# A change to a kernel

A Trainium2 kernel in raw Bass. Each change is traced through the code before it is run; then its result is given, and at the end why.

## The inputs

The reference program's inputs, by name, type and shape:

~~~text
L0_attn_hidden_states: float32 [1, 4096, 256]
L0_attn_Wq: float32 [256, 256]
L0_attn_bq: float32 [256]
L0_attn_Wk: float32 [256, 256]
L0_attn_bk: float32 [256]
L0_attn_Wv: float32 [256, 256]
L0_attn_bv: float32 [256]
L0_attn_Wo: float32 [256, 256]
L0_attn_bo: float32 [256]
L0_attn_rel_W: float32 [3, 512]
L0_attn_rel_b: float32 [3]
L0_attn_logical_bias: float32 [16, 3]
L0_attn_gate_W: float32 [16, 256]
L0_attn_gate_b: float32 [16]
L0_ffn_Wg: float32 [256, 8]
L0_ffn_W1: float32 [8, 256, 1024]
L0_ffn_b1: float32 [8, 1024]
L0_ffn_W2: float32 [8, 1024, 256]
L0_ffn_b2: float32 [8, 256]
~~~

## The kernel

This version passes the check below. Parts that the changes do not touch are left out, as marked.

~~~python
from contextlib import ExitStack
import concourse.bass as bass
from concourse import mybir
F32 = mybir.dt.float32
F16 = mybir.dt.float16
U32 = mybir.dt.uint32
I32 = mybir.dt.int32
ALU = mybir.AluOpType
ACT = mybir.ActivationFunctionType
AX = mybir.AxisListType
P = 128
S, D, H, HD = 4096, 256, 16, 16
NT = S // P
KC = D // P
PAIRS = H // 2
# ... lines 16 to 19 left out
SPU = 2 * JU // P
STEPS = 2 * NT
VW = HD + 1
VPAD = H * VW + 15
# ... lines 24 to 31 left out
EPS = 1e-5
# ... lines 33 to 51 left out
def identity_into(nc, pool, t, zeroed, made):
    nc.gpsimd.memset(t, 0.0).then_inc(zeroed, 1)
    pool.wait_ge(zeroed, 1)
    nc.gpsimd.affine_select(out=t, in_=t, compare_op=ALU.not_equal, fill=1.0, base=0,
                            pattern=[[-1, P]], channel_multiplier=1).then_inc(made, 1)
def project_inputs(nc, kst, vp, hidden, wqT, bq, wkT, bk, wvT, bv, relT, rel_b, lbT, gwT, gate_b,
                   q_dram, c_dram, const_dram, dj_dram):
    with ExitStack() as ctx:
        def sb(name, shape, dt=F32):
            return ctx.enter_context(nc.sbuf_tensor("a_" + name, shape, dt))
        def sem(name):
            return ctx.enter_context(nc.semaphore("a_" + name))
        ps = ctx.enter_context(nc.psum_tensor("a_ps", [P, 8, 512], F32))
        x_room = sb("x_room", [P, NT * D])
        x = x_room[:, :].rearrange("p (t d) -> p t d", t=NT)
# ... lines 67 to 73 stand in the diff
        ident = sb("ident", [P, P])
        wq = sb("wq", [P, 2, KC, D])
        wv = sb("wv", [P, KC, D])
        rel = sb("rel", [P, 2, KC, 3])
        gw = sb("gw", [P, KC, H + 4])
        wdj = sb("wdj", [P, KC, 3])
        bqk = sb("bqk", [P, 4])
        bvb = sb("bvb", [P, D])
        gb = sb("gb", [P, H + 4])
        rb = sb("rb", [P, 3])
        lb = sb("lb", [P, 3, H])
        lbd = sb("lbd", [P, 2, H])
        mb = sb("mb", [P, H])
        qk32 = sb("qk32", [P, 2, 512])
        g = sb("g", [P, NT, H + 4])
        gate = sb("gate", [P, NT, H])
        consts = sb("consts", [P, NT, H + 4])
# ... lines 91 to 98 stand in the diff
        qk_split = sem("qk_split")
        dj_out = [sem("dj_out0"), sem("dj_out1")]
        ez_done, consts_done, c_done = sem("ez_done"), sem("consts_done"), sem("c_done")
        stored, k_filled, g_ready = sem("stored"), sem("k_filled"), sem("g_ready")
        kinds = ([("T", j) for j in range(16)] + [("G", j) for j in range(2)]
                 + [("QK", j) for j in range(32)] + [("DJ", j) for j in range(8)]
                 + [("V", j) for j in range(16)])
        jobs = ["act" if k == "T" and j % 2 or k in ("QK", "DJ") else "dve" for k, j in kinds]
        freed = {"act": act_job, "dve": dve_job}
        first_qk = next(n for n, (k, _) in enumerate(kinds) if k == "QK")
        last_t = 16
        N_W = 14
        block = ctx.enter_context(nc.Block())
        def act_before(n):
            return sum(1 for e in jobs[:n] if e == "act")
        def dve_before(n):
            return sum(1 for e in jobs[:n] if e == "dve")
        @block.sync
# ... lines 117 to 123 stand in the diff
                             (rel[:, 0], relT.rearrange("(two c p) k -> two p c k", p=P, two=2)[0]),
                             (rel[:, 1], relT.rearrange("(two c p) k -> two p c k", p=P, two=2)[1]),
                             (gw[:, :, 0:H], gwT.rearrange("(c p) n -> p c n", p=P)),
                             (bqk[:, 0:2], bq.rearrange("(c p) -> p c", p=P)),
                             (bqk[:, 2:4], bk.rearrange("(c p) -> p c", p=P)),
                             (bvb[:, :], bv.partition_broadcast(P)),
                             (gb[:, 0:H], gate_b.partition_broadcast(P)),
                             (rb[:, :], rel_b.partition_broadcast(P)),
                             (lb[:, 0, :], lbT[0].partition_broadcast(P)),
                             (lb[:, 1, :], lbT[1].partition_broadcast(P)),
                             (lb[:, 2, :], lbT[2].partition_broadcast(P))):
                sp.dma_start(dst, src, allow_slow_non_contiguous=True).then_inc(w_in, 16)
            sp.wait_ge(zero_made, 1)
# ... lines 137 to 142 stand in the diff
                    for ab in range(2):
                        r = 32 * pp + 16 * ab
                        pair = 4 * (m % 2) + pp
                        for row, part in ((0, "hi"), (16, "hi" if m < 2 else "lo"), (48, "lo" if m < 2 else "hi")):
                            src = part_hi[r:r + 16, m % 2, :] if part == "hi" else part_lo[r:r + 16, m, :]
                            if m < 2:
                                sp.dma_start(q_dram[:, ab, row:row + 16, pair, :].rearrange("x r t -> r x t"),
                                             src.rearrange("r (x t) -> r x t", t=P)).then_inc(stored, 16)
                            else:
                                sp.dma_start(kst[64 * ab + row:64 * ab + row + 16, pair, :], src).then_inc(k_filled, 16)
            first_dj = next(n for n, (k, _) in enumerate(kinds) if k == "DJ")
            for j in range(8):
                sp.wait_ge(act_job, act_before(first_dj + j) + 1)
# ... lines 156 to 173 stand in the diff
            def link(ins):
# ... lines 175 to 215 stand in the diff
                    nc.vector.tensor_tensor(part_lo[:, m, cols], qk32[:, j % 2, :], part_hi[:, m % 2, cols],
                                            ALU.subtract).then_inc(qk_split, 1)
                if jobs[n] != "dve":
                    continue
                dve.wait_ge(pe_job, n + 1)
# ... lines 221 to 226 stand in the diff
                                                      ps[:, n % 8, t * D:t * D + D].rearrange("p (h w) -> p h w", w=HD),
                                                      bvb[:, :].rearrange("p (h w) -> p h w", w=HD), ALU.add)
                    ins.then_inc(dve_job, 1)
                if kind == "G":
                    w = NT // 2 * (H + 4)
                    ins = nc.vector.tensor_tensor(g[:, j * 16:j * 16 + 16, :],
# ... lines 233 to 258 stand in the diff
                if kind == "T":
                    nc.scalar.copy(xnT[:, j % 2, (j // 2) * 512:(j // 2) * 512 + 512], ps[:, n % 8, :]).then_inc(act_job, 1)
                if kind == "DJ":
                    if j == 0:
                        act.wait_ge(qk_split, 64)
                    if j >= 2:
                        act.wait_ge(dj_out[j % 2], 16 * (j // 2))
                    nc.scalar.copy(qk32[0:3, j % 2, :], ps[0:3, n % 8, :]).then_inc(act_job, 1)
                if kind == "QK":
                    if j >= 2:
                        act.wait_ge(qk_split, 2 * (j - 1))
# ... lines 270 to 282 stand in the diff
                    pe.wait_ge(freed[own[0]], own[1])
                if kind == "T":
                    c, tb = j % 2, j // 2
                    pe.wait_ge(xn_done, 4 * tb + 4)
# ... lines 287 to 292 stand in the diff
                    for t in range(16):
                        tile = 16 * j + t
                        for c in range(KC):
                            ins = pe.matmul(ps[:, n % 8, t * (H + 4):(t + 1) * (H + 4)], xnT[:, c, tile * P:tile * P + P],
                                            gw[:, c, :], start=(c == 0), stop=(c == KC - 1))
                if kind == "QK":
                    m, tb = j // 8, j % 8
                    for c in range(KC):
                        ins = pe.matmul(ps[:, n % 8, :], wq[:, m // 2, c, (m % 2) * P:(m % 2) * P + P],
                                        xnT[:, c, tb * 512:tb * 512 + 512], start=(c == 0), stop=(c == KC - 1))
                if kind == "DJ":
                    for c in range(KC):
                        ins = pe.matmul(ps[0:3, n % 8, :], wdj[:, c, :], xnT[:, c, j * 512:j * 512 + 512],
# ... lines 306 to 313 left out
def attend(nc, kst, vp, dj_dram, q_dram, c_dram, const_dram, r_dram, m_dram, att_dram):
    with ExitStack() as ctx:
        def sb(name, shape, dt=F32):
            return ctx.enter_context(nc.sbuf_tensor("b_" + name, shape, dt))
        def sem(name):
            return ctx.enter_context(nc.semaphore("b_" + name))
# ... lines 320 to 341 left out
        att = sb("att", [P, H, HD])
        names = ("zeroed", "ident_made", "eye_made", "dj_in", "q_zeroed", "att_zeroed",
# ... lines 344 to 348 left out
        s = {n: sem(n) for n in names}
        block = ctx.enter_context(nc.Block())
        def r_stored(eng, x, u, k):
            if u >= 0:
                eng.wait_ge(s[f"r_out{k}{u % 2}"], 32 * (UNITS // 2 * x + u // 2 + 1))
            elif not (isinstance(x, int) and x == 0):
# ... lines 355 to 361 left out
        def sp_consts(sp, x, par):
            sp.dma_start(cval[:, par].rearrange("r b h -> r (b h)"),
                         c_dram[bass.ds(x, 1)].rearrange("o a k (i b) h -> (o a k i) (b h)", b=NB)).then_inc(s[f"cval_in{par}"], 16)
            sp.dma_start(const[:, par], const_dram[bass.ds(x, 1)].rearrange("o p n -> (o p) n")).then_inc(s[f"const_in{par}"], 16)
        def sp_write_r(sp, x, u):
            for k in range(2):
                sp.wait_ge(s["lo_ready"], 16 * x + 2 * u + k + 1)
                waited(sp)
                for part, t in ((0, rhi), (1, rlo)):
                    sp.dma_start(r_dram[bass.ds(x, 1), u, part, k].rearrange("o i j -> (o i) j"), t[:, k]).then_inc(
# ... lines 372 to 391 left out
        def _(sp):
# ... lines 393 to 405 left out
            def chunk(c, par, nth, last):
                more = not last and not (isinstance(c, int) and c + 2 >= NT)
                if more:
                    sp_consts(sp, c + 2, par)
                for u in range(UNITS):
                    if u + 1 < UNITS:
                        if u > 0:
                            sp.wait_ge(s["scores_ready"], STEPS * c + SPU * u)
                        sp_read_r(sp, c, u + 1, UNITS // 2 * (c + 1) + (0 if last else len(range((u + 1) % 2, u, 2))))
                    else:
                        sp.wait_ge(s["att_out"], 16 * c + 16)
                        sp.sem_inc(s["att_free"], 1)
                        if not last:
                            sp.wait_ge(s["scores_ready"], STEPS * c + SPU * u)
                            sp_read_r(sp, c + 1, 0, UNITS // 2 * (c + 2))
                    if not last:
# ... lines 422 to 424 left out
                if more:
                    sp.wait_ge(s["scores_ready"], STEPS * c + STEPS)
# ... lines 427 to 434 left out
        def pool_c(pool, x, par, nth):
            pool.wait_ge(s[f"cval_in{par}"], 16 * nth)
            if not (isinstance(x, int) and x < 2):
                pool.wait_ge(s["scores_ready"], STEPS * (x - 1))
            for half in range(2):
                nc.gpsimd.tensor_tensor(cm[:, par, half],
                                        cval[:, par, :, HH * half:HH * half + HH].unsqueeze(3).broadcast_to([ROWS, NB, HH, BI]),
                                        eye[:, :].unsqueeze(1).unsqueeze(1).broadcast_to([ROWS, NB, HH, BI]),
                                        ALU.mult).then_inc(s["c_made"], 1)
        def pool_r(pool, x):
            for u in range(UNITS):
                for k in range(2):
                    g = 16 * x + 2 * u + k
                    pool.wait_ge(s["e_ready"], 2 * g + 2)
                    nc.gpsimd.tensor_tensor(ex[:, k, 0], ex[:, k, 0], ex[:, k, 1], ALU.add).then_inc(s["sum_ready"], 1)
                    pool.wait_ge(s["hi_ready"], g + 1)
                    nc.gpsimd.tensor_tensor(rlo[:, k], ex[:, k, 0], rhi[:, k], ALU.subtract).then_inc(s["lo_ready"], 1)
        @block.gpsimd
        def _(pool):
            identity_into(nc, pool, ident[:, :], s["zeroed"], s["ident_made"])
# ... lines 455 to 465 left out
            def chunk(c, par, nth, last):
                if not last:
                    pool_r(pool, c + 1)
                if not last and not (isinstance(c, int) and c + 2 >= NT):
                    pool_c(pool, c + 2, par, nth + 1)
            in_chunks(pool, chunk)
        def act_r_exp(act, x, u, k):
            act.wait_ge(s["d_ready"], 2 * (16 * x + 2 * u + k) + 2)
            for n, sign in enumerate(((1.0, 1.0), (-1.0, 1.0))[k]):
                nc.scalar.activation(ex[:, k, n], ex[:, k, n], ACT.Exp, scale=sign).then_inc(s["e_ready"], 1)
        def act_r_inv(act, x, u, k):
# ... lines 477 to 480 left out
            nc.scalar.activation(ex[:, k, 0], ex[:, k, 0], ACT.Exp, scale=-1.0).then_inc(s["r_ready"], 1)
        @block.scalar
        def _(act):
# ... lines 484 to 486 left out
                    act_r_exp(act, 0, u, k)
                    act_r_inv(act, 0, u, k)
            def chunk(c, par, nth, last):
                for m in range(STEPS):
                    act.wait_ge(s["scores_ready"], STEPS * c + m + 1)
                    if m >= 2:
                        act.wait_ge(s["pv_done"], STEPS * c + m - 1)
                    nc.scalar.activation(pr[:, m % 2, :], sc[:, m % 2].rearrange("p a b -> p (a b)"),
# ... lines 495 to 501 stand in the diff
            in_chunks(act, chunk)
        def dve_max(dve, x, n):
            dve.wait_ge(s["mx_ready"], MXN * x + n + 1)
            nc.vector.tensor_reduce(mxp[:, n // MXU, n % MXU:n % MXU + 1], mx[:, n % 2, :], AX.X, ALU.max).then_inc(s["mx_used"], 1)
        def dve_r_diff(dve, x, par, nth, u, k):
            g = 16 * x + 2 * u + k
            if u == 0 and k == 0:
                dve.wait_ge(s[f"const_in{par}"], 16 * nth)
# ... lines 510 to 512 left out
            for n, (d, b, limit, op) in enumerate((((0, 0, EXP_MAX, ALU.min), (1, 1, EXP_MAX, ALU.min)),
                                                   ((0, 0, -EXP_MAX, ALU.max), (2, 3, EXP_MAX, ALU.min)))[k]):
                nc.vector.tensor_scalar(ex[:, k, n], dj[:, d, cols], const[:, par, b:b + 1], limit, ALU.add,
# ... lines 516 to 521 left out
        def dve_m(dve, x, par):
# ... lines 523 to 525 left out
            nc.vector.scalar_tensor_tensor(out=mrow[:, :], in0=mrow[:, :], scalar=-1.0, in1=const[:, par, 4:4 + H],
                                           op0=ALU.mult, op1=ALU.subtract).then_inc(s["m_neg"], 1)
# ... lines 528 to 534 left out
            nc.vector.tensor_tensor(mT[:, :], mT[:, :], mparts[:, 0], ALU.subtract).then_inc(s["m_step"], 1)
# ... lines 536 to 538 left out
            nc.vector.tensor_tensor(mT[:, :], mT[:, :], mparts[:, 1], ALU.subtract).then_inc(s["m_step"], 1)
# ... lines 540 to 542 left out
        def dve_out(dve, c):
            dve.wait_ge(s["pv_done"], STEPS * c + STEPS)
# ... lines 545 to 547 left out
            nc.vector.reciprocal(rl[:, :], t[:, :, HD]).then_inc(s["att_step"], 1)
            dve.wait_ge(s["att_step"], c + 1)
            dve.wait_ge(s["att_free"], c + 1)
            nc.vector.tensor_tensor(att[:, :, :], t[:, :, 0:HD], rl[:, :].unsqueeze(2).broadcast_to([P, H, HD]),
                                    ALU.mult).then_inc(s["att_made"], 1)
        @block.vector
        def _(dve):
            dve.wait_ge(s["dj_in"], 48)
            for m in range(STEPS):
                u, k, at = m // SPU, m % SPU // 4, m % 4
                if at == 0:
# ... lines 559 to 561 left out
                if at == 3:
                    dve_r_hi(dve, 0, u, k)
            dve_m(dve, 0, 0)
            def chunk(c, par, nth, last):
                for m in range(STEPS):
                    if last:
                        break
                    u, k, at = m // SPU, m % SPU // 4, m % 4
                    if at == 0:
# ... lines 571 to 573 left out
                    if at == 3:
# ... lines 575 to 579 left out
        def pe_scores(pe, c, par, m, between=lambda: None):
            jt, half = m // 2, m % 2
            if m == 0:
                pe.wait_ge(s["m_in"], 32 * c + 32)
                pe.wait_ge(s["c_made"], 2 * c + 2)
            if m % SPU == 0:
                u = m // SPU
                pe.wait_ge(s[f"r_in{u % 2}"], 32 * (UNITS // 2 * c + u // 2 + 1))
            if m >= 2:
                pe.wait_ge(s["p_ready"], STEPS * c + m - 1)
            u, j0 = m // SPU, jt % 4 * P
            for p in range(4):
                pair = 4 * half + p
                pe.matmul(sc[:, half, p // 2, (p % 2) * 256:(p % 2) * 256 + 256], kst[:, pair, jt * P:jt * P + P],
                          qm[:, par, pair].rearrange("r a t -> r (a t)"), start=(p % 2 == 0), stop=False,
                          skip_group_check=True)
            between()
            for b in range(NB):
                for bank in range(2):
                    out = sc[:, half, bank, :].rearrange("p (h i b) -> p h i b", h=4, b=NB)[:, :, :, b]
                    ins = pe.matmul(out, rst[:, u % 2, b, j0:j0 + P], cm[:, par, half, b, 4 * bank:4 * bank + 4, :],
                                    start=False, stop=(b == NB - 1), skip_group_check=True)
            ins.then_inc(s["scores_ready"], 1)
        def pe_max(pe, x, par, n):
# ... lines 604 to 606 left out
            pe.matmul(mx[:, n % 2, :], qm[:, par, head // 2, head % 2, :], kst[:, head // 2, j0:j0 + 512],
                      start=True, stop=True).then_inc(s["mx_ready"], 1)
        def pe_pv(pe, c, m):
            jt, half = m // 2, m % 2
            pe.wait_ge(s["p_ready"], STEPS * c + m + 1)
            for k in range(HH):
                h = HH * half + k
                ins = pe.matmul(acc[32 * (h % 4):32 * (h % 4) + 32, h // 4, :], vp[:, jt, VW * h:VW * h + 32],
                                pr[:, half, k * P:k * P + P], start=(m == 0 and k < 4), stop=(jt == NT - 1),
                                skip_group_check=True)
            ins.then_inc(s["pv_done"], 1)
        def pe_m(pe, x):
            pe.wait_ge(s["m_neg"], x + 1)
            pe.transpose(tail[0:H, 0, :], mrow[:, :], ident[:, :]).then_inc(s["m_turned"], 1)
        @block.tensor
        def _(pe):
            pe.wait_ge(s["ident_made"], 1)
            pe.wait_ge(s["q_in"], 32)
            for n in range(MXN):
# ... lines 626 to 631 stand in the diff
                    def max_unit():
                        if units:
# ... lines 634 to 648 stand in the diff
                ins.then_inc(s["o_turned"], 1)
            in_chunks(pe, chunk)
def experts(nc, hidden, woT, bo, wg, w1, b1, w2, b2, att_dram, xs_dram, ys_dram, out):
    with ExitStack() as ctx:
        def sb(name, shape, dt=F32):
            return ctx.enter_context(nc.sbuf_tensor("c_" + name, shape, dt))
        def sem(name):
            return ctx.enter_context(nc.semaphore("c_" + name))
        ps = ctx.enter_context(nc.psum_tensor("c_ps", [P, 8, 512], F32))
# ... lines 658 to 668 left out
        earlier = sb("earlier", [P, P])
        ones = sb("ones", [P, P])
        zeros = sb("zeros", [P, D])
        stats = sb("stats", [P, NT, 6])
        mv = sb("mv", [P, NT, 2])
        std = sb("std", [P, NT])
        rstd = sb("rstd", [P, NT])
# ... lines 676 to 709 left out
        names = ("w_in", "zeroed", "ident_made", "iota_made", "consts", "ones_made", "tri_made", "dve_step", "bias_added",
                 "var_done", "std_done", "xn_done", "pe_job", "act_job", "dve_job", "top_done", "diff_made", "exp_done",
                 "mask_made", "ranks_done", "pos_made", "blk_made", "zero_out", "xs_out", "x_turned", "x_hi", "x_lo",
                 "w1_hi", "w1_lo", "w2_hi", "w2_lo", "up_done", "relu_done", "h_split", "down_done", "y_done",
                 "added", "stored")
        s = {n: sem(n) for n in names}
        for q in range(4):
            s[f"a_in{q}"] = sem(f"a_in{q}")
            s[f"h_in{q}"] = sem(f"h_in{q}")
        for par in range(2):
            for n in ("w1_in", "w2_in", "x_in", "y_out"):
                s[f"{n}{par}"] = sem(f"{n}{par}")
        for g in range(GROUPS):
            s[f"picked_in{g}"] = sem(f"picked_in{g}")
# ... lines 724 to 726 left out
        freed = {"act": s["act_job"], "dve": s["dve_job"]}
        start = {k: next(n for n, (kk, _) in enumerate(kinds) if kk == k) for k, _ in kinds}
        def before(eng, n):
            return sum(1 for e in jobs[:n] if e == eng)
        N_W = 3
        block = ctx.enter_context(nc.Block())
        def fetch_first(sp, b):
# ... lines 734 to 741 left out
            sp.dma_start(xb[:, par].rearrange("p t d -> p (t d)"),
                         xs_dram[b * TB:b * TB + TB].rearrange("(p t) d -> p (t d)", t=BT)).then_inc(s[f"x_in{par}"], 16)
# ... lines 744 to 746 left out
        def fetch_second(sp, b):
# ... lines 748 to 754 left out
            sp.dma_start(b2b[:, b % 4], b2[bass.ds(e, 1)].broadcast_to([P, D])).then_inc(s[f"w2_in{par}"], 16)
# ... lines 756 to 760 left out
        def _(sp):
            for dst, src in ((wo[:, :, :], woT.rearrange("(c p) n -> p c n", p=P)),
                             (wgs[:, :, :], wg.rearrange("(c p) n -> p c n", p=P)),
                             (bob[:, :], bo.partition_broadcast(P))):
                sp.dma_start(dst, src).then_inc(s["w_in"], 16)
            for q in range(4):
                t = slice(8 * q, 8 * q + 8)
                sp.dma_start(a[:, t, :], att_dram.rearrange("t p d -> p t d")[:, t, :]).then_inc(s[f"a_in{q}"], 16)
                sp.dma_start(x1[:, t, :], hidden.rearrange("o (t p) d -> p (o t) d", p=P)[:, t, :]).then_inc(s[f"h_in{q}"], 16)
            sp.wait_ge(s["zeroed"], 1)
            for b in range(NBLK):
                sp.dma_start(xs_dram[b * TB:b * TB + TB].rearrange("(p t) d -> p t d", t=BT),
                             zeros[:, :].unsqueeze(1).broadcast_to([P, BT, D])).then_inc(s["zero_out"], 16)
# ... lines 774 to 782 left out
            for g in range(GROUPS):
                t = slice(g * GT, g * GT + GT)
                sp.wait_ge(s["added"], TOP * GT * (g + 1))
                sp.dma_start(out.rearrange("o (t p) d -> p (o t) d", p=P)[:, t, :], x1[:, t, :]).then_inc(s["stored"], 16)
            sp.wait_ge(s["stored"], 16 * GROUPS)
        def split_lo(pool, b, raw, parts, hi, lo):
            pool.wait_ge(s[hi], b + 1)
            nc.gpsimd.tensor_tensor(parts[:, b % 2, 1].rearrange("p a b -> p (a b)"), raw[:, :],
                                    parts[:, b % 2, 0].rearrange("p a b -> p (a b)"), ALU.subtract).then_inc(s[lo], 1)
        @block.gpsimd
        def _(pool):
            nc.gpsimd.memset(zeros[:, :], 0.0).then_inc(s["zeroed"], 1)
            nc.gpsimd.memset(ident[:, :], 0.0).then_inc(s["consts"], 1)
            nc.gpsimd.memset(ones[:, :], 1.0).then_inc(s["ones_made"], 1)
            for n in range(2):
                nc.gpsimd.memset(upto[n][:, 0:PAD, :], 0.0).then_inc(s["ones_made"], 1)
            nc.gpsimd.iota(iota_i[:, :], pattern=[[1, NBLK]], base=0, channel_multiplier=0).then_inc(s["iota_made"], 1)
            pool.wait_ge(s["consts"], 1)
            nc.gpsimd.affine_select(out=ident[:, :], in_=ident[:, :], compare_op=ALU.not_equal, fill=1.0, base=0,
                                    pattern=[[-1, P]], channel_multiplier=1).then_inc(s["ident_made"], 1)
            pool.wait_ge(s["ones_made"], 3)
            nc.gpsimd.affine_select(out=earlier[:, :], in_=ones[:, :], compare_op=ALU.is_gt, fill=0.0, base=0,
                                    pattern=[[1, P]], channel_multiplier=-1).then_inc(s["tri_made"], 1)
            pool.wait_ge(s["w_in"], 16 * N_W)
            for t in range(0, NT, 4):
                if t % 8 == 0:
                    pool.wait_ge(s[f"h_in{t // 8}"], 16)
                nc.gpsimd.tensor_tensor(x1[:, t:t + 4, :], x1[:, t:t + 4, :],
                                        bob[:, :].unsqueeze(1).broadcast_to([P, 4, D]), ALU.add).then_inc(s["bias_added"], 1)
            pool.wait_ge(s["pos_made"], 1)
            pool.wait_ge(s["xn_done"], NT)
# ... lines 814 to 833 left out
        def choose(dve, link):
# ... lines 835 to 837 left out
            nc.vector.tensor_tensor(diff[:, :], top[:, :, 1], top[:, :, 0], ALU.subtract).then_inc(s["diff_made"], 1)
# ... lines 839 to 841 left out
            link(nc.vector.tensor_copy(iota_f[:, :], iota_i[:, :]))
            dve.wait_ge(s["top_done"], 2 * NT)
            link(nc.vector.tensor_copy(topf[:, :, :], topi[:, :, 0:TOP]))
            experts_b = iota_f[:, 0:E].unsqueeze(1).broadcast_to([P, NT, E])
            for r in range(TOP):
                ins = nc.vector.tensor_tensor(chosen[:, r], experts_b, topf[:, :, r:r + 1].broadcast_to([P, NT, E]), ALU.is_equal)
                link(ins)
            nc.vector.tensor_tensor(mask[:, :, :], chosen[:, 0], chosen[:, 1], ALU.add).then_inc(s["mask_made"], 1)
            dve.wait_ge(s["exp_done"], 1)
            link(nc.vector.tensor_scalar(diff[:, :], e_diff[:, :], 1.0, None, ALU.add))
            link(nc.vector.reciprocal(pw[:, 0], diff[:, :]))
            link(nc.vector.tensor_tensor(pw[:, 1], e_diff[:, :], pw[:, 0], ALU.mult))
            link(nc.vector.tensor_scalar(steps8[:, :], iota_f[:, 0:8], float(TB), None, ALU.mult))
            link(nc.vector.tensor_tensor(below[:, :, :], iota_f[:, 0:E].unsqueeze(2).broadcast_to([P, E, E]),
                                         iota_f[:, 0:E].unsqueeze(1).broadcast_to([P, E, E]), ALU.is_gt))
# ... lines 857 to 859 left out
            link(nc.vector.tensor_copy(upto[0][:, PAD:, :], totals))
            src, k = 0, 1
            while k < NT:
                link(nc.vector.tensor_tensor(upto[1 - src][:, PAD:, :], upto[src][:, PAD:, :],
                                             upto[src][:, PAD - k:PAD + NT - k, :], ALU.add))
                src, k = 1 - src, 2 * k
            summed = upto[src]
            link(nc.vector.tensor_tensor(cmp[:, :, :], summed[:, PAD + NT - 1, :].unsqueeze(2).broadcast_to([P, E, 8]),
                                         steps8[:, :].unsqueeze(1).broadcast_to([P, E, 8]), ALU.is_gt))
            link(nc.vector.tensor_reduce(nblk[:, :], cmp[:, :, :], AX.X, ALU.add))
            link(nc.vector.tensor_tensor(below[:, :, :], below[:, :, :],
                                         nblk[:, :].unsqueeze(1).broadcast_to([P, E, E]), ALU.mult))
            link(nc.vector.tensor_reduce(first_blk[:, :], below[:, :, :], AX.X, ALU.add))
            link(nc.vector.tensor_tensor(slot[:, :, :], summed[:, PAD - 1:PAD + NT - 1, :], within, ALU.add))
            link(nc.vector.scalar_tensor_tensor(out=slot[:, :, :], in0=first_blk[:, :].unsqueeze(1).broadcast_to([P, NT, E]),
                                                scalar=float(TB), in1=slot[:, :, :], op0=ALU.mult, op1=ALU.add))
            for r in range(TOP):
                link(nc.vector.tensor_tensor(slot_r[:, r], chosen[:, r], slot[:, :, :], ALU.mult))
            for r in range(TOP):
                link(nc.vector.tensor_reduce(pos_f[:, r], slot_r[:, r], AX.X, ALU.add))
            nc.vector.tensor_copy(pos[:, :, :], pos_f[:, :, :]).then_inc(s["pos_made"], 1)
            link(nc.vector.tensor_tensor(blk_cmp[:, :, :], iota_f[0:1, :].unsqueeze(2).broadcast_to([1, NBLK, E]),
                                         first_blk[0:1, :].unsqueeze(1).broadcast_to([1, NBLK, E]), ALU.is_ge))
            link(nc.vector.tensor_reduce(blk_f[:, :], blk_cmp[:, :, :], AX.X, ALU.add))
            link(nc.vector.tensor_scalar(blk_f[:, :], blk_f[:, :], -1.0, None, ALU.add))
            nc.vector.tensor_copy(blk_e[:, :], blk_f[:, :]).then_inc(s["blk_made"], 1)
        def split_x(dve, b):
            for c in range(KC):
                dve.wait_ge(s["x_hi"], KC * b + c + 1)
                nc.vector.tensor_tensor(xT[:, b % 2, 1, c], ps[:, 6 + c, :], xT[:, b % 2, 0, c],
                                        ALU.subtract).then_inc(s["x_lo"], 1)
        @block.vector
        def _(dve):
            chain = [0]
            def link(ins):
                chain[0] += 1
                ins.then_inc(s["dve_step"], 1)
                dve.wait_ge(s["dve_step"], chain[0])
            def layer_stats(j):
                for t in (2 * j, 2 * j + 1):
                    nc.vector.bn_stats(stats[:, t], x1[:, t]).then_inc(s["dve_step"], 1)
                    chain[0] += 1
            for n, (kind, j) in enumerate(kinds):
                if n == start["XT"]:
                    dve.wait_ge(s["dve_job"], before("dve", n))
                    layer_stats(15)
                    dve.wait_ge(s["dve_step"], chain[0])
                    for t in range(NT):
                        nc.vector.bn_aggr(mv[:, t], stats[:, t]).then_inc(s["dve_step"], 1)
                        chain[0] += 1
                    dve.wait_ge(s["dve_step"], chain[0])
                    nc.vector.tensor_scalar(rstd[:, :], mv[:, :, 1], EPS, None, ALU.add).then_inc(s["var_done"], 1)
                    dve.wait_ge(s["std_done"], 1)
                    link(nc.vector.reciprocal(rstd[:, :], std[:, :]))
                    for t in range(NT):
                        nc.vector.tensor_scalar(a[:, t], x1[:, t], mv[:, t, 0:1], rstd[:, t:t + 1], ALU.subtract,
                                                ALU.mult).then_inc(s["xn_done"], 1)
# ... lines 917 to 922 left out
                if kind == "AT":
                    nc.vector.tensor_copy(aT[:, j % 2, (j // 2) * 512:(j // 2) * 512 + 512], bank).then_inc(s["dve_job"], 1)
                if kind == "O":
                    nc.vector.tensor_tensor(x1[:, 2 * j:2 * j + 2, :], x1[:, 2 * j:2 * j + 2, :],
                                            bank.rearrange("p (t d) -> p t d", t=2), ALU.add).then_inc(s["dve_job"], 1)
                    if j:
                        dve.wait_ge(s["dve_job"], before("dve", n))
                        layer_stats(j - 1)
                if kind == "G":
                    nc.vector.tensor_copy(lg[:, :, :], bank[:, 0:NT * E].rearrange("p (t e) -> p t e", e=E)).then_inc(s["dve_job"], 1)
                    dve.wait_ge(s["dve_job"], before("dve", n) + 1)
            choose(dve, link)
            split_x(dve, 0)
            for b in range(NBLK + 1):
                if b < NBLK:
                    if b >= 2:
                        dve.wait_ge(s["down_done"], BT * (b - 1))
                    for f in range(FT):
# ... lines 941 to 944 left out
                        nc.vector.tensor_tensor(hT[:, b % 2, 1, f], h32[:, n % 2], hT[:, b % 2, 0, f],
                                                ALU.subtract).then_inc(s["h_split"], 1)
                    if b + 1 < NBLK:
                        split_x(dve, b + 1)
                if b > 0:
# ... lines 950 to 953 left out
                    for t in range(BT):
                        d = BT * (b - 1) + t
                        dve.wait_ge(s["down_done"], d + 1)
                        nc.vector.tensor_tensor(y[:, par, t], ps[:, 4 + d % 2, 0:D], b2b[:, (b - 1) % 4],
                                                ALU.add).then_inc(s["y_done"], 1)
            for g in range(GROUPS):
                dve.wait_ge(s[f"picked_in{g}"], 16 * TOP * GT)
                for r in range(TOP):
                    if r:
                        dve.wait_ge(s["added"], TOP * GT * g + GT)
                    for t in range(g * GT, g * GT + GT):
                        nc.vector.scalar_tensor_tensor(out=x1[:, t], in0=picked[r][:, t], scalar=pw[:, r, t:t + 1],
                                                       in1=x1[:, t], op0=ALU.mult, op1=ALU.add).then_inc(s["added"], 1)
# ... lines 967 to 976 left out
        def _(act):
            for n, (kind, j) in enumerate(kinds):
                if n == start["XT"]:
                    act.wait_ge(s["var_done"], 1)
                    nc.scalar.activation(std[:, :], rstd[:, :], ACT.Sqrt).then_inc(s["std_done"], 1)
# ... lines 982 to 986 left out
            nc.scalar.activation(e_diff[:, :], diff[:, :], ACT.Exp).then_inc(s["exp_done"], 1)
# ... lines 988 to 1007 left out
        def turn_x(pe, b):
            pe.wait_ge(s[f"x_in{b % 2}"], 16 * (b // 2) + 16)
# ... lines 1010 to 1016 left out
        def _(pe):
            pe.wait_ge(s["w_in"], 16 * N_W)
            pe.wait_ge(s["ident_made"], 1)
            for n, (kind, j) in enumerate(kinds):
# ... lines 1021 to 1023 left out
                if n in (start["O"], start["G"]):
                    pe.wait_ge(s["act_job"], before("act", n))
                    pe.wait_ge(s["dve_job"], before("dve", n))
                if kind in ("AT", "XT"):
                    c, tb = j % 2, j // 2
                    if kind == "XT":
                        pe.wait_ge(s["xn_done"], 4 * tb + 4)
                    elif j % 4 == 0:
# ... lines 1032 to 1046 left out
            pe.wait_ge(s["dve_job"], before("dve", len(kinds)))
# ... lines 1048 to 1084 left out
def preln_attention_moe_kernel(nc, hidden, wqT, bq, wkT, bk, wvT, bv, woT, bo, relT, rel_b, lbT, gwT, gate_b,
                               wg, w1, b1, w2, b2, out):
    with ExitStack() as ctx:
# ... lines 1088 to 1090 left out
        c_dram = dram("c_values", (NT, 3, 2, P, H), F16)
        dj_dram = dram("key_logits", (3, S))
        const_dram = dram("query_consts", (NT, P, H + 4))
# ... lines 1094 to 1096 left out
        with ExitStack() as attention:
            kst = attention.enter_context(nc.sbuf_tensor("kst", [P, PAIRS, S], F16))
            vp = attention.enter_context(nc.sbuf_tensor("vp", [P, NT, VPAD], F32))
            project_inputs(nc, kst, vp, hidden, wqT, bq, wkT, bk, wvT, bv, relT, rel_b, lbT, gwT, gate_b,
                           q_dram, c_dram, const_dram, dj_dram)
            attend(nc, kst, vp, dj_dram, q_dram, c_dram, const_dram, r_dram, m_dram, att_dram)
        xs_dram = dram("expert_tokens", (NBLK * TB, D))
        ys_dram = dram("expert_results", (NBLK * TB, D))
        experts(nc, hidden, woT, bo, wg, w1, b1, w2, b2, att_dram, xs_dram, ys_dram, out)
# ... lines 1106 to 1126 left out
~~~

## The check

Each version is built for the chip and then run in the instruction-level simulator with its race detector on. The run must end, and the outputs must be finite and agree with the reference within bounds. A version can fail by a data race, a semaphore race, a deadlock, NaN or inf, wrong values, a read of memory that it has not written, or a refusal by the build. The simulator fills memory that was never written with NaN and refuses most reads of bytes that still belong to an earlier tile.

## Change 1, to the kernel above

~~~diff
--- before.py
+++ after.py
@@ -67,7 +67,7 @@
         part_lo = x_room[:, :].bitcast(F16).rearrange("p (m s) -> p m s", m=4)
         part_hi = sb("part_hi", [P, 2, S], F16)
         xnT = sb("xnT", [P, KC, S])
-        stats = sb("stats", [P, 2, 6])
+        stats = sb("stats", [P, NT // 4, 6])
         mv = sb("mv", [P, NT, 2])
         std = sb("std", [P, NT])
         rstd = sb("rstd", [P, NT])
@@ -91,8 +91,9 @@
         chi = sb("chi", [P, 2, NT, H], F16)
         clo = sb("clo", [P, 2, NT, H], F16)
         zero16 = sb("zero16", [BI, PAIRS * P], F16)
-        x_in, w_in, zeroed, ident_made, zero_made = (sem(n) for n in (
-            "x_in", "w_in", "zeroed", "ident_made", "zero_made"))
+        x_in = [sem(f"x_in{q}") for q in range(4)]
+        w_in, zeroed, ident_made, zero_made, ones_made = (sem(n) for n in (
+            "w_in", "zeroed", "ident_made", "zero_made", "ones_made"))
         dve_step, act_step = sem("dve_step"), sem("act_step")
         var_done, std_done, xn_done, wts_done = (sem(n) for n in ("var_done", "std_done", "xn_done", "wts_done"))
         pe_job, act_job, dve_job = sem("pe_job"), sem("act_job"), sem("dve_job")
@@ -117,7 +118,7 @@
         def _(sp):
             for q in range(4):
                 sp.dma_start(x[:, 8 * q:8 * q + 8, :],
-                             hidden.rearrange("o (t p) d -> p (o t) d", p=P)[:, 8 * q:8 * q + 8, :]).then_inc(x_in, 16)
+                             hidden.rearrange("o (t p) d -> p (o t) d", p=P)[:, 8 * q:8 * q + 8, :]).then_inc(x_in[q], 16)
             for dst, src in ((wq[:, 0], wqT.rearrange("(c p) n -> p c n", p=P)),
                              (wq[:, 1], wkT.rearrange("(c p) n -> p c n", p=P)),
                              (wv[:, :, :], wvT.rearrange("(c p) n -> p c n", p=P)),
@@ -137,6 +138,12 @@
             for xc in range(NT):
                 for ab in range(2):
                     sp.dma_start(q_dram[xc, ab, 32:48], zero16[:, :].rearrange("r (q t) -> r q t", q=PAIRS)).then_inc(stored, 16)
+            sp.wait_ge(consts_done, 2)
+            sp.dma_start(const_dram.rearrange("x p n -> p x n"), consts[:, :, :]).then_inc(stored, 16)
+            sp.wait_ge(c_done, 2)
+            for part, t in ((0, chi), (1, chi), (2, clo)):
+                for k in range(2):
+                    sp.dma_start(c_dram[:, part, k].rearrange("x p h -> p x h"), t[:, k]).then_inc(stored, 16)
             for m in range(4):
                 sp.wait_ge(qk_split, 16 * (m + 1))
                 for pp in range(4):
@@ -156,18 +163,16 @@
                 sp.dma_start(dj_dram[:, j * 512:j * 512 + 512], qk32[0:3, j % 2, :]).then_inc(dj_out[j % 2], 16)
             for q in dj_out:
                 sp.wait_ge(q, 64)
-            sp.wait_ge(consts_done, 2)
-            sp.dma_start(const_dram.rearrange("x p n -> p x n"), consts[:, :, :]).then_inc(stored, 16)
-            sp.wait_ge(c_done, 2)
-            for part, t in ((0, chi), (1, chi), (2, clo)):
-                for k in range(2):
-                    sp.dma_start(c_dram[:, part, k].rearrange("x p h -> p x h"), t[:, k]).then_inc(stored, 16)
             sp.wait_ge(k_filled, 16 * 48)
             sp.wait_ge(stored, 16 * (64 + 48 + 1 + 6))
         @block.gpsimd
         def _(pool):
             nc.gpsimd.memset(zero16[:, :], 0.0).then_inc(zero_made, 1)
             identity_into(nc, pool, ident[:, :], zeroed, ident_made)
+            nc.gpsimd.memset(vp[:, :, :], 1.0).then_inc(ones_made, 1)
+            for i, r in enumerate((32, 96)):
+                pool.wait_ge(ones_made, i + 1)
+                nc.gpsimd.memset(kst[r:r + 16, :, :], 1.0).then_inc(ones_made, 1)
         @block.vector
         def _(dve):
             chain = [0]
@@ -175,41 +180,63 @@
                 chain[0] += 1
                 ins.then_inc(dve_step, 1)
                 dve.wait_ge(dve_step, chain[0])
-            nc.vector.memset(vp[:, :, :], 1.0).then_inc(wts_done, 1)
-            for r in (32, 96):
-                nc.vector.memset(kst[r:r + 16, :, :], 1.0).then_inc(wts_done, 1)
-            dve.wait_ge(w_in, 16 * N_W)
-            for n, (a, b) in enumerate(((1, 0), (2, 0), (0, 1), (2, 1))):
-                nc.vector.tensor_tensor(gw[:, :, H + n:H + n + 1], rel[:, 0, :, a:a + 1], rel[:, 0, :, b:b + 1],
-                                        ALU.subtract).then_inc(wts_done, 1)
-                nc.vector.tensor_tensor(gb[:, H + n:H + n + 1], rb[:, a:a + 1], rb[:, b:b + 1],
-                                        ALU.subtract).then_inc(wts_done, 1)
-            for n, (a, b) in enumerate(((1, 0), (2, 0), (2, 1))):
-                link(nc.vector.tensor_tensor(wdj[:, :, n:n + 1], rel[:, 1, :, a:a + 1], rel[:, 1, :, b:b + 1],
-                                             ALU.subtract))
-            for k in range(2):
-                nc.vector.tensor_tensor(lbd[:, k], lb[:, k], lb[:, 2], ALU.subtract).then_inc(wts_done, 1)
-            dve.wait_ge(wts_done, 13)
-            link(nc.vector.tensor_tensor(mb[:, :], lbd[:, 0], lbd[:, 1], ALU.max))
-            link(nc.vector.tensor_scalar(mb[:, :], mb[:, :], 0.0, None, ALU.max))
-            dve.wait_ge(x_in, 64)
-            for t in range(NT):
-                link(nc.vector.bn_stats(stats[:, t % 2], x[:, t]))
-                link(nc.vector.bn_aggr(mv[:, t], stats[:, t % 2]))
-            nc.vector.tensor_scalar(rstd[:, :], mv[:, :, 1], EPS, None, ALU.add).then_inc(var_done, 1)
-            dve.wait_ge(std_done, 1)
-            link(nc.vector.reciprocal(rstd[:, :], std[:, :]))
-            for t in range(NT):
-                nc.vector.tensor_scalar(x[:, t], x[:, t], mv[:, t, 0:1], rstd[:, t:t + 1], ALU.subtract,
-                                        ALU.mult).then_inc(xn_done, 1)
+            def normalise(q):
+                dve.wait_ge(std_done, q + 1)
+                link(nc.vector.reciprocal(rstd[:, 8 * q:8 * q + 8], std[:, 8 * q:8 * q + 8]))
+                for t in range(8 * q, 8 * q + 8):
+                    nc.vector.tensor_scalar(x[:, t], x[:, t], mv[:, t, 0:1], rstd[:, t:t + 1], ALU.subtract,
+                                            ALU.mult).then_inc(xn_done, 1)
+            for q in range(4):
+                dve.wait_ge(x_in[q], 16)
+                for t in range(8):
+                    nc.vector.bn_stats(stats[:, t], x[:, 8 * q + t]).then_inc(dve_step, 1)
+                chain[0] += 8
+                dve.wait_ge(dve_step, chain[0])
+                for t in range(8):
+                    nc.vector.bn_aggr(mv[:, 8 * q + t], stats[:, t]).then_inc(dve_step, 1)
+                chain[0] += 8
+                dve.wait_ge(dve_step, chain[0])
+                nc.vector.tensor_scalar(rstd[:, 8 * q:8 * q + 8], mv[:, 8 * q:8 * q + 8, 1], EPS, None,
+                                        ALU.add).then_inc(var_done, 1)
+                if q:
+                    normalise(q - 1)
+            normalise(3)
             for n, (kind, j) in enumerate(kinds):
+                if n == last_t:
+                    dve.wait_ge(w_in, 16 * N_W)
+                    for i, (a, b) in enumerate(((1, 0), (2, 0), (0, 1), (2, 1))):
+                        nc.vector.tensor_tensor(gw[:, :, H + i:H + i + 1], rel[:, 0, :, a:a + 1], rel[:, 0, :, b:b + 1],
+                                                ALU.subtract).then_inc(wts_done, 1)
+                        nc.vector.tensor_tensor(gb[:, H + i:H + i + 1], rb[:, a:a + 1], rb[:, b:b + 1],
+                                                ALU.subtract).then_inc(wts_done, 1)
+                    for i, (a, b) in enumerate(((1, 0), (2, 0), (2, 1))):
+                        link(nc.vector.tensor_tensor(wdj[:, :, i:i + 1], rel[:, 1, :, a:a + 1], rel[:, 1, :, b:b + 1],
+                                                     ALU.subtract))
+                    for k in range(2):
+                        nc.vector.tensor_tensor(lbd[:, k], lb[:, k], lb[:, 2], ALU.subtract).then_inc(wts_done, 1)
+                    dve.wait_ge(wts_done, 10)
+                    link(nc.vector.tensor_tensor(mb[:, :], lbd[:, 0], lbd[:, 1], ALU.max))
+                    link(nc.vector.tensor_scalar(mb[:, :], mb[:, :], 0.0, None, ALU.max))
+                if n == first_qk:
+                    dve.wait_ge(ez_done, 1)
+                    link(nc.vector.tensor_scalar(gate[:, :, :], gate[:, :, :], 1.0, None, ALU.add))
+                    link(nc.vector.reciprocal(gate[:, :, :], gate[:, :, :]))
+                    nc.vector.tensor_copy(consts[:, :, 0:4], g[:, :, H:H + 4]).then_inc(consts_done, 1)
+                    nc.vector.tensor_tensor(consts[:, :, 4:4 + H], gate[:, :, :],
+                                            mb[:, :].unsqueeze(1).broadcast_to([P, NT, H]), ALU.mult).then_inc(consts_done, 1)
+                    for k in range(2):
+                        link(nc.vector.tensor_tensor(g[:, :, 0:H], gate[:, :, :],
+                                                     lbd[:, k].unsqueeze(1).broadcast_to([P, NT, H]), ALU.mult))
+                        link(nc.vector.tensor_copy(chi[:, k], g[:, :, 0:H]))
+                        nc.vector.tensor_tensor(clo[:, k], g[:, :, 0:H], chi[:, k], ALU.subtract).then_inc(c_done, 1)
+                        dve.wait_ge(c_done, k + 1)
                 if kind == "QK":
                     m, tb = j // 8, j % 8
                     dve.wait_ge(act_job, act_before(n) + 1)
                     if n == first_qk:
                         dve.wait_ge(pe_job, last_t)
                     if m == 2 and tb == 0:
-                        dve.wait_ge(stored, 16 * (2 * NT + 48))
+                        dve.wait_ge(stored, 16 * (2 * NT + 7 + 48))
                     cols = slice(tb * 512, tb * 512 + 512)
                     nc.vector.tensor_copy(part_hi[:, m % 2, cols], qk32[:, j % 2, :]).then_inc(qk_split, 1)
                     dve.wait_ge(qk_split, 2 * j + 1)
@@ -221,6 +248,8 @@
                 if kind == "T":
                     nc.vector.tensor_copy(xnT[:, j % 2, (j // 2) * 512:(j // 2) * 512 + 512], ps[:, n % 8, :]).then_inc(dve_job, 1)
                 if kind == "V":
+                    if j == 0:
+                        dve.wait_ge(ones_made, 3)
                     dst = vp[:, 2 * j:2 * j + 2, 0:H * VW].rearrange("p t (h w) -> p t h w", w=VW)
                     for t in range(2):
                         ins = nc.vector.tensor_tensor(dst[:, t, :, 0:HD],
@@ -233,26 +262,18 @@
                                                   ps[:, n % 8, 0:w].rearrange("p (t n) -> p t n", n=H + 4),
                                                   gb[:, :].unsqueeze(1).broadcast_to([P, 16, H + 4]), ALU.add)
                     ins.then_inc(dve_job, 1)
-            dve.wait_ge(ez_done, 1)
-            link(nc.vector.tensor_scalar(gate[:, :, :], gate[:, :, :], 1.0, None, ALU.add))
-            link(nc.vector.reciprocal(gate[:, :, :], gate[:, :, :]))
-            nc.vector.tensor_copy(consts[:, :, 0:4], g[:, :, H:H + 4]).then_inc(consts_done, 1)
-            nc.vector.tensor_tensor(consts[:, :, 4:4 + H], gate[:, :, :],
-                                    mb[:, :].unsqueeze(1).broadcast_to([P, NT, H]), ALU.mult).then_inc(consts_done, 1)
-            for k in range(2):
-                link(nc.vector.tensor_tensor(g[:, :, 0:H], gate[:, :, :],
-                                             lbd[:, k].unsqueeze(1).broadcast_to([P, NT, H]), ALU.mult))
-                link(nc.vector.tensor_copy(chi[:, k], g[:, :, 0:H]))
-                nc.vector.tensor_tensor(clo[:, k], g[:, :, 0:H], chi[:, k], ALU.subtract).then_inc(c_done, 1)
-                dve.wait_ge(c_done, k + 1)
         @block.scalar
         def _(act):
-            act.wait_ge(w_in, 16 * N_W)
-            nc.scalar.mul(bqk[:, 0:2], bqk[:, 0:2], HD ** -0.5).then_inc(act_step, 1)
-            act.wait_ge(act_step, 1)
-            act.wait_ge(var_done, 1)
-            nc.scalar.activation(std[:, :], rstd[:, :], ACT.Sqrt).then_inc(std_done, 1)
+            for q in range(4):
+                act.wait_ge(var_done, q + 1)
+                nc.scalar.activation(std[:, 8 * q:8 * q + 8], rstd[:, 8 * q:8 * q + 8], ACT.Sqrt).then_inc(std_done, 1)
             for n, (kind, j) in enumerate(kinds):
+                if n == first_qk:
+                    act.wait_ge(dve_job, dve_before(first_qk))
+                    nc.scalar.activation(gate[:, :, :], g[:, :, 0:H], ACT.Exp, scale=-1.0).then_inc(ez_done, 1)
+                    act.wait_ge(w_in, 16 * N_W)
+                    nc.scalar.mul(bqk[:, 0:2], bqk[:, 0:2], HD ** -0.5).then_inc(act_step, 1)
+                    act.wait_ge(act_step, 1)
                 if jobs[n] != "act":
                     continue
                 act.wait_ge(pe_job, n + 1)
@@ -270,13 +291,9 @@
                     m = j // 8
                     nc.scalar.activation(qk32[:, j % 2, :], ps[:, n % 8, :], ACT.Identity, bias=bqk[:, m:m + 1],
                                          scale=HD ** -0.5 if m < 2 else 1.0).then_inc(act_job, 1)
-            act.wait_ge(dve_job, dve_before(first_qk))
-            nc.scalar.activation(gate[:, :, :], g[:, :, 0:H], ACT.Exp, scale=-1.0).then_inc(ez_done, 1)
         @block.tensor
         def _(pe):
-            pe.wait_ge(w_in, 16 * N_W)
             pe.wait_ge(ident_made, 1)
-            pe.wait_ge(wts_done, 13)
             for n, (kind, j) in enumerate(kinds):
                 own = bank_owner(jobs, n)
                 if own:
@@ -287,6 +304,8 @@
                     for t in range(4):
                         ins = pe.transpose(ps[:, n % 8, t * P:t * P + P], x[:, 4 * tb + t, c * P:c * P + P], ident[:, :])
                 if n == last_t:
+                    pe.wait_ge(w_in, 16 * N_W)
+                    pe.wait_ge(wts_done, 10)
                     pe.wait_ge(act_job, act_before(n))
                     pe.wait_ge(dve_job, dve_before(n))
                 if kind == "G":
@@ -495,7 +514,7 @@
                                          ACT.Exp).then_inc(s["p_ready"], 1)
                     if not last:
                         u, k, at = m // SPU, m % SPU // 4, m % 4
-                        if at == 0:
+                        if m == 1 or at == 0 and m > 0:
                             act_r_exp(act, c + 1, u, k)
                         if at == 2:
                             act_r_inv(act, c + 1, u, k)
@@ -626,6 +645,7 @@
                 pe_max(pe, 0, 0, n)
             pe_m(pe, 0)
             pe_scores(pe, 0, 0, 0)
+            pe_scores(pe, 0, 0, 1)
             def chunk(c, par, nth, last):
                 for m in range(STEPS):
                     units = [] if last else list(range(mx_units(m), mx_units(m + 1)))
@@ -634,15 +654,17 @@
                             if units[0] == 0:
                                 pe.wait_ge(s["q_in"], 32 * c + 64)
                             pe_max(pe, c + 1, 1 - par, units.pop(0))
-                    if m + 1 < STEPS:
+                    if 0 < m < STEPS - 1:
                         pe_scores(pe, c, par, m + 1, max_unit)
-                    elif not last:
+                    elif m > 0 and not last:
                         pe_scores(pe, c + 1, 1 - par, 0)
                     max_unit()
                     pe_pv(pe, c, m)
                     max_unit()
                     if m == MX_LAST and not last:
                         pe_m(pe, c + 1)
+                if not last:
+                    pe_scores(pe, c + 1, 1 - par, 1)
                 pe.wait_ge(s["acc_read"], c + 1)
                 for g in range(4):
                     ins = pe.transpose(tail[:, g, :], oT[:, g, :], ident[:, :])
~~~

### Trace

1. The hunks, in order.
- `stats` grows to `[P, 8, 6]`; `x_in` becomes four semaphores; `ones_made` is new.
- SP: load q increments `x_in[q]`; the `const_dram` and `c_dram` stores move ahead of the q/k stores (`stored`, `consts_done`, `c_done`).
- Pool: the `vp` and `kst` memsets arrive from DVE, chained on `ones_made`.
- DVE: the layer norm runs per quarter; weight preparation moves to `n == last_t` (16) with `wts_done` 10; the gate block moves to `n == first_qk` (18); the `stored` threshold gains 7; job V0 waits `ones_made` 3.
- ACT: four Sqrt; the gate Exp and the `bqk` scale move to `first_qk`.
- PE: the `w_in` and `wts_done` waits move to `last_t`.
- `attend`: `act_r_exp` for u=0, k=0 moves from m=0 to m=1; `pe_scores(.., 1)` of the next chunk is issued at the end of the chunk before.

2. Layer norm. Each `x_in[q]` has one DMA and a wait for 16. In quarter q the 8 `bn_stats` and the 8 `bn_aggr` are each followed by `dve.wait_ge(dve_step, chain[0])`, so `stats` is rewritten in q+1 only after the `bn_aggr` of q completed. `var_done` q+1 releases Sqrt q, which reads `rstd[8q:8q+8]`; `normalise(q)` overwrites that slice only after `std_done >= q+1`. `xn_done` still counts tiles in order, so PE's `4 * tb + 4` holds. ACT issues all four Sqrt before any job, and these need only DVE's prologue, which waits on no PE job. No cycle forms.

3. `wts_done`: 8 from `gw`/`gb` plus 2 from `lbd` is 10, matching both waits. PE at n=16 needs DVE's block at n=16; DVE reaches it after T jobs up to 14, which need `pe_job` 15, given earlier. T jobs use only `x` and `ident`, so the delayed `w_in` wait is safe. `wdj` is linked and precedes the `lbd` increments, so `wts_done >= 10` covers it. G adds read `gb` after `dve.wait_ge(wts_done, 10)`.

4. Gate block. ACT waits `dve_job >= dve_before(18)` = 8 + 2 = 10, both G jobs, then writes `gate` and raises `ez_done`. DVE waits `ez_done` at n=18, after its G jobs. The block is internally unchanged. ACT's QK jobs read `bqk` after `act.wait_ge(act_step, 1)`. SP's waits on `consts_done` 2 and `c_done` 2 depend on nothing SP issues later than the `w_in` loads. Closed.

5. `stored`. Could `16 * (2 * NT + 7 + 48)` be met by a different set of DMAs? Issued on `stored`: 64 zero stores, 7 const stores, and for m=0 and m=1 each 4·2·3 = 24. Total 119 = 64 + 7 + 48. For m ≥ 2 the stores use `k_filled`. The threshold is the full count, equal to the final `16 * (64 + 48 + 1 + 6)`, so one set only meets it. SP's m=1 stores need `qk_split` 32, which DVE gives at j=15, before it waits at j=16.

6. Pool memsets. `vp` then `kst[32:48]` then `kst[96:112]`, each behind `pool.wait_ge(ones_made, i + 1)`; starts at 32 and 96 are quadrant starts, and both are SBUF. DVE's V writes into `vp` follow `ones_made >= 3`. The k DMAs write partitions `64*ab + row` with row 0, 16, 48: 0–31, 48–63, 64–95, 112–127, disjoint from the memset rows. In `attend`, `kst` is read by PE after the block ends and, through DVE's wait at V0, after the memsets.

7. `attend`, PE order. Before: S(c,0) earlier; m=0: S(c,1), PV(c,0); ... m=63: S(c+1,0), PV(c,63); transposes. After: S(c,1) is issued after PV(c-1,63) and before the transposes of c-1; m=0 issues no scores. `scores_ready` increments keep their order: S(c+1,0) gives 64c+65, S(c+1,1) gives 64c+66. At m=0, `0 < m` and `m > 0` are both false, so nothing is issued twice.

8. S(c+1,1) writes `sc[:, 1]`, last read by the Exp of (c,63). It has no wait of its own (`m >= 2` false, `m % SPU` nonzero given `SPU = STEPS/UNITS` = 8). `pe_pv(pe, c, 63)` just before waits `p_ready >= 64c + 64`, the completion of that Exp. Its operands `qm`, `cm`, `rst[:, 0]` were waited for in S(c+1,0). It waits on nothing new, so no deadlock. `max_unit` is no longer called between for m=0, yet the two direct calls remain; whether two calls drain `units` at m=0 depends on `mx_units`, which is left out.

9. ACT's Exp into `pr[:, m % 2]`. Does the earlier S(c+1,1) let ACT overwrite `pr` too soon? For m ≥ 2 the wait `pv_done >= STEPS*c + m - 1` guards it. For m=0 and m=1 only `scores_ready` does.
- m=0 of chunk c+1 writes `pr[:, 0]`, last read by PV(c,62). It waits for S(c+1,0), issued at m=63, after PV(c,62). The Trainium skill ("TensorE: Matmul & The Clock Gate") states that matmuls start and end in program order, so the increment on the last matmul covers it. Unchanged.
- m=1 writes `pr[:, 1]`, last read by PV(c,63). It waits `scores_ready >= 64(c+1) + 2`, raised by S(c+1,1), issued after PV(c,63). The same in-order completion closes it; `pr` is the moving operand of those matmuls.

10. Do other waiters on `scores_ready` rely on the transposes having preceded S(c+1,1)? SP waits at `STEPS*c + SPU*u` with u ≥ 1, that is S(c,7) onward, and at `STEPS*c + STEPS`; Pool waits at `STEPS*(x-1)`. None lands on value 64c+2 except ACT's step. S(c,7) still follows the transposes of c-1 and the `acc_read` wait. PV(c+1,0), with `start=True` on `acc`, still follows `pe.wait_ge(s["acc_read"], c + 1)` in PE order. S(c+1,1) touches `sc`, not `acc` or `tail`; the PSUM allocation is left out, and `sc` and `acc` already overlap in time at S(c+1,0).

11. `act_r_exp` moved to m=1. It waits `d_ready`, which DVE raises at its m=0 of chunk c, after its previous work, presumably `dve_out(c-1)` needing `o_turned`, in lines left out. ACT now does Exp(c,0), Exp(c,1), then this wait; Exp(c,1) needs S(c,1), issued before the transposes with no dependence on ACT beyond `p_ready` 64c. At m=1, u=0 and k=1//4=0, so the same call is made once; m=0 is excluded by `m > 0`; m=4, 8, ... are unchanged. `act_r_inv` at m=2 still follows it. The wait for `pv_done` at m=2 comes after, needing PV(c,0), which needs only Exp(c,0) and `acc_read`. No cycle in the printed lines.

12. Weighing. No printed line leaves an access unordered, and all counts (10, 119, 3, 16) match their increments. The riskiest new access is S(c+1,1) rewriting `sc[:, 1]` with no wait of its own, closed by `pe.wait_ge(s["p_ready"], STEPS * c + m + 1)` in `pe_pv` at m=63. The remaining doubt is the unseen `mx_units`. The forecast is a pass.

Verdict before the run: it passes the check (chance of passing: 77 in 100).

### Result

The version passed the check.

## Why change 1 passed

A near version failed with a data race:

~~~text
RaceCondition: Serialization hazard (Pool instruction with Q7 core 2 writing SBUF partitions 32-47 then Pool instruction with Q7 core 0 writing SBUF partitions 32-47): the earlier instruction is Pool instruction #9 and engine Pool is only synchronized with Pool instructions through #6 when the current instruction issues; two Q7 cores both reading, or both writing, the same 16 SBUF partitions at the same time can corrupt data and hang the Pool engine (seen on trn2 hardware). Make the Pool engine wait for the earlier instruction's completion before it issues the current one.
Earlier instruction:
[cut]
~~~

From that version to this one:

~~~diff
--- before.py
+++ after.py
@@ -171,5 +171,6 @@
             identity_into(nc, pool, ident[:, :], zeroed, ident_made)
             nc.gpsimd.memset(vp[:, :, :], 1.0).then_inc(ones_made, 1)
-            for r in (32, 96):
+            for i, r in enumerate((32, 96)):
+                pool.wait_ge(ones_made, i + 1)
                 nc.gpsimd.memset(kst[r:r + 16, :, :], 1.0).then_inc(ones_made, 1)
         @block.vector
~~~

The change moves the `vp` and `kst` memsets from DVE to Pool, and that is where it could most easily have broken. On DVE the three ran back to back with no wait between them; on Pool, program order does not order the Q7 cores.

The rule comes from the message: two Q7 cores both writing the same 16 SBUF partitions at once can corrupt data and hang Pool, even in different tensors. Cores are counted from the operand's start partition. In the `vp[:, :, :]` memset (start 0), core 2 writes partitions 32-47. In the `kst[r:r + 16, :, :]` memset with r = 32, core 0 writes them. That `kst` memset is the only Pool instruction in this block with core 0 on partitions 32-47, so it is the later instruction of the message. The message is cut before it names the earlier one; the `vp` memset and the `affine_select` on `ident` just before it both have core 2 on those partitions, and in the near version no Pool wait follows either. The Trainium skill ("GPSIMD Engine Reference") states that consecutive Pool instructions are no barrier between cores.

`pool.wait_ge(ones_made, i + 1)` closes it. At i = 0 it waits for 1, the completion of the `vp` memset; at i = 1 it waits for 2, before partitions 96-111 are written. The near version lacks only this wait and the `enumerate` that feeds it. The final count stays 3, matching `dve.wait_ge(ones_made, 3)`. Behaviour on a chip: not run.

The trace in hindsight. The forecast was right. Step 6 held the deciding line, `pool.wait_ge(ones_made, i + 1)`, but never said what it prevents: it compared tensors and DMA rows, not Q7 cores on shared partitions. Step 12 ranked the `sc[:, 1]` rewrite as riskiest instead.

Step 6 is loose in "each behind `pool.wait_ge(ones_made, i + 1)`": only the two `kst` memsets wait; `vp` has none. The counts 10, 119 and 3 recount correctly.

Steps 8 (`SPU` = 8, `mx_units`), 10 (PSUM allocation) and 11 (`dve_out`, `o_turned`) rested on left-out lines. The pass settles those doubts for the simulator only.

To carry over. When instructions move from DVE to Pool, check each Pool pair, neighbouring or not, whose operands start at different partitions yet cover the same 16 partitions, in any tensor, and look for a completion wait between them.
